# A change to a kernel

A Trainium2 kernel in raw Bass. Each change is traced through the code before it is run; then its result is given, and at the end why.

## The inputs

The reference program's inputs, by name, type and shape:

~~~text
L0_attn_input_states: float32 [4, 256, 256]
L0_attn_in_proj_w: float32 [10304, 256]
L0_attn_conv_w: float32 [6144, 1, 4]
L0_attn_conv_b: float32 [6144]
L0_attn_dt_bias: float32 [64]
L0_attn_A_log: float32 [64]
L0_attn_D: float32 [64]
L0_attn_norm_w: float32 [4096]
L0_attn_out_proj_w: float32 [256, 4096]
L0_ffn_Wr: float32 [32, 256]
L0_ffn_U: float32 [32, 256, 16]
L0_ffn_V: float32 [32, 16, 256]
L0_ffn_attr: float32 [32, 32]
L0_ffn_Wa: float32 [1, 32]
L1_attn_Wq: float32 [256, 256]
L1_attn_bq: float32 [256]
L1_attn_Wk: float32 [256, 256]
L1_attn_bk: float32 [256]
L1_attn_Wv: float32 [256, 256]
L1_attn_bv: float32 [256]
L1_attn_Wo: float32 [256, 256]
L1_attn_bo: float32 [256]
L1_ffn_w_gate: float32 [256, 1024]
L1_ffn_w_up: float32 [256, 1024]
L1_ffn_w_down: float32 [1024, 256]
~~~

## The kernel

This version passes the check below. Parts that the changes do not touch are left out, as marked.

~~~python
from contextlib import ExitStack
import concourse.bass as bass
from concourse import mybir
F32 = mybir.dt.float32
BF16 = mybir.dt.bfloat16
F16 = mybir.dt.float16
U32 = mybir.dt.uint32
ALU = mybir.AluOpType
ACT = mybir.ActivationFunctionType
AX = mybir.AxisListType
P = 128
TOK, BATCH, SEQ, EMB = 1024, 4, 256, 256
TT = TOK // P
KE = EMB // P
HALF = TOK // 2
HT = HALF // P
# ... lines 17 to 22 left out
EXPERTS, RANK = 32, 16
AH, AD = 16, 16
# ... lines 25 to 27 left out
X_SCALE, W_SCALE = 2048.0, 64.0
UNSCALE = 1.0 / (X_SCALE * W_SCALE)
def build(nc, t_in, out):
    ctx = ExitStack()
    with ctx:
        def sb(name, shape, dt=F32):
            return ctx.enter_context(nc.sbuf_tensor(name, shape, dt))
        def sem(name):
            return ctx.enter_context(nc.semaphore(name))
        bank = [ctx.enter_context(nc.psum_tensor(f"bank{i}", [P, 512], F32)) for i in range(8)]
        ident = sb("ident", [P, P])
# ... lines 39 to 47 left out
        expert_no = sb("expert_no", [P, EXPERTS])
# ... lines 49 to 54 left out
        dtr16 = sb("dtr16", [P, 2, KE, HEADS + EXPERTS], F16)
        w_a = sb("w_a", [P, EXPERTS])
        wqk16 = sb("wqk16", [P, 2, 2, KE, 4 * P], F16)
        wv16 = sb("wv16", [P, 2, KE, EMB], F16)
        wo = sb("wo", [P, 4, EMB])
# ... lines 60 to 62 left out
        bv = sb("bv_sb", [P, EMB])
        bo = sb("bo_sb", [P, EMB])
        x = sb("x_sb", [P, TT, EMB])
        xn = sb("xn", [P, TT, EMB])
        x16 = [sb(n, [P, KE, TOK], F16) for n in ("xh", "xl")]
        gff = sb("gff", [P, TT, EMB])
        s0 = sb("s0", [P, TT, EMB])
        s1 = sb("s1", [P, TT, EMB])
# ... lines 71 to 75 left out
        ssq = sb("ssq", [P, 2, HALF])
# ... lines 77 to 80 left out
        wring = sb("wring", [P, 4, 2, KE, P])
        wt16 = sb("wt16", [P, 2, 2, 2, KE, P], F16)
# ... lines 83 to 88 left out
        at = [0]
        def carve(n):
            at[0] += n
            return area[:, at[0] - n:at[0]]
        bt = [carve(TOK) for _ in range(2)]
        ct = [carve(TOK) for _ in range(2)]
        cv = [carve(HALF) for _ in range(2)]
        hs = carve(HALF)
        hT = [carve(HALF).rearrange("p (t c) -> p t c", t=HT) for _ in range(2)]
        sg = [carve(HALF) for _ in range(2)]
        yg = [carve(HALF) for _ in range(2)]
        sq = [carve(HALF) for _ in range(2)]
        r1 = carve(HALF).rearrange("p (t h i) -> p t h i", t=HT, h=4)
        e1 = carve(HALF).rearrange("p (t h i) -> p t h i", t=HT, h=4)
        e2 = carve(HALF).rearrange("p (t h i) -> p t h i", t=HT, h=4)
        ms = carve(HALF).rearrange("p (t h i) -> p t h i", t=HT, h=4)
        mc = carve(HALF).rearrange("p (t h i) -> p t h i", t=HT, h=4)
        early = at[0]
# ... lines 107 to 127 stand in the diff
        vb = carve(1024).rearrange("p (k h d) -> p k h d", k=2, h=AH)
        pr = [carve(512).rearrange("p (q k) -> p q k", q=2) for _ in range(2)]
        pn = [carve(512).rearrange("p (q k) -> p q k", q=2) for _ in range(2)]
        pT = [carve(512).rearrange("p (k q) -> p k q", k=2) for _ in range(2)]
        oT = carve(1024).rearrange("p (n q) -> p n q", n=4)
        nmx = carve(32).rearrange("p (h q) -> p h q", h=AH)
        den = carve(32).rearrange("p (q h) -> p q h", q=2)
        rden = carve(32).rearrange("p (q h) -> p q h", q=2)
        sgu = [carve(512) for _ in range(2)]
        wgu16 = carve(4096).bitcast(F16).rearrange("p (s a k m g c) -> p s a k m g c", s=2, a=2, k=KE, m=4, g=2)
        hm = s0[:, :, :].rearrange("p t e -> p (t e)").rearrange("p (m t) -> p m t", m=4)
        ha = dd[:, :, :].rearrange("p h i -> p (h i)").rearrange("p (m t) -> p m t", m=4)
        hk = gc[:, :, :, :].rearrange("p t g i -> p (t g i)").rearrange("p (m t) -> p m t", m=4)
        g1 = [carve(512) for _ in range(2)]
        cmpb = carve(1536).bitcast(BF16).rearrange("p (n t) -> p n t", n=6)
        wins = carve(1024).bitcast(BF16).rearrange("p (n t) -> p n t", n=4)
        assert at[0] <= AREA
# ... lines 145 to 150 left out
        aw = sb("aw", [P, EXPERTS])
# ... lines 152 to 159 left out
        pool_const = sem("pool_const")
# ... lines 161 to 163 left out
        xT_done = sem("xT_done")
# ... lines 165 to 168 left out
        sc_done = sem("sc_done")
        route_exp = sem("route_exp")
        hu_done = sem("hu_done")
        hug_ready = sem("hug_ready")
        huT_done = sem("huT_done")
        huT_ready = sem("huT_ready")
        moe_done = sem("moe_done")
        gff_ready = sem("gff_ready")
# ... lines 177 to 208 left out
        early16 = sem("early16")
        attn16 = sem("attn16")
        attn_hi = sem("attn_hi")
        cmp_done = sem("cmp_done")
        wins_ready = sem("wins_ready")
# ... lines 214 to 222 left out
        pT_done = sem("pT_done")
        pT_ready = sem("pT_ready")
        pv_done = sem("pv_done")
        pn_ready = sem("pn_ready")
# ... lines 227 to 233 stand in the diff
        hk_ready = sem("hk_ready")
        g1_ready = sem("g1_ready")
        y_ready = sem("y_ready")
        y_out = sem("y_out")
        chain = sem("chain")
        conv_step = sem("conv_step")
        rden_ready = sem("rden_ready")
        ff_step = sem("ff_step")
# ... lines 242 to 249 left out
        def _(sp_):
            sp_.dma_start(x[:, 0:HT, :], x_dram[:, 0:HT, :]).then_inc(x_in, 16)
            sp_.dma_start(x[:, HT:TT, :], x_dram[:, HT:TT, :]).then_inc(x_in, 16)
            for dst, name in ((ident, "ident"), (later, "later"), (chunk, "chunk"), (upto, "upto"), (diag, "diag"),
# ... lines 254 to 260 left out
            sp_.dma_start(dtr[:, :, HEADS:HEADS + EXPERTS], t_in["w_router"].rearrange("(k p) s -> p k s", p=P)).then_inc(const_in, 16)
            sp_.dma_start(w_a[:, :], t_in["w_a"].partition_broadcast(P)).then_inc(moe_in, 16)
            sp_.dma_start(attr.rearrange("p a b -> p (a b)"), t_in["attr"].partition_broadcast(P)).then_inc(moe_in, 16)
            sp_.dma_start(w_u.rearrange("p (k s) -> p k s", k=KE), t_in["w_u"].rearrange("(k p) s -> p k s", p=P)).then_inc(moe_in, 16)
            sp_.dma_start(w_v, t_in["w_v"].rearrange("(k p) e -> p k e", p=P)).then_inc(moe_in, 16)
            base = 2 * INTER
            for g in range(GROUPS):
# ... lines 268 to 272 left out
                if g == 3:
                    sp_.dma_start(w_out, t_in["w_out"].rearrange("(c p) e -> p c e", p=P)).then_inc(wout_in, 16)
                    sp_.dma_start(wv, t_in["wv"].rearrange("(k p) e -> p k e", p=P)).then_inc(wv_in, 16)
# ... lines 276 to 282 left out
            sp_.dma_start(big[:, 0:2048].rearrange("p (k c) -> p k c", k=KE),
                          t_in["w_gate"].rearrange("(k p) c -> p k c", p=P)).then_inc(ff_in, 16)
            sp_.dma_start(big[:, 2048:4096].rearrange("p (k c) -> p k c", k=KE),
# ... lines 286 to 288 left out
            for h in range(2):
                sp_.wait_ge(y_ready, 2 * h + 2)
                sp_.dma_start(out_dram[:, h * HT:(h + 1) * HT, :], s1[:, h * HT:(h + 1) * HT, :]).then_inc(y_out, 16)
            sp_.wait_ge(y_out, 32)
        @block.gpsimd
        def _(pool):
# ... lines 295 to 301 stand in the diff
            pool.memset(ssq[:, :, :], 0.0).then_inc(ssq_done, 1)
            pool.memset(mb[:, :, :, :, :], 0.0).then_inc(pool_const, 1)
            def hi_part(raw_slot, slot, landed):
                pool.wait_ge(w_in[raw_slot], landed)
                pool.tensor_tensor(wt16[:, slot, 0, :, :, :].rearrange("p a k c -> p (a k c)"),
                                   wring[:, raw_slot, :, :, :].rearrange("p a k c -> p (a k c)"),
                                   w_scale[:, :].broadcast_to([P, 2 * KE * P]), ALU.mult)\
                    .then_inc(wh_ready, 1)
            pool.wait_ge(pool_const, 3)
            hi_part(0, 0, 32)
            hi_part(1, 1, 32)
# ... lines 313 to 318 stand in the diff
                    pool.dma_start(wqk[:, i, k, :, 0:AD], t_in[name][k * P:(k + 1) * P, :].rearrange("p (h d) -> p h d", h=AH))\
                        .then_inc(attn_in, 16)
            for b, name in ((bq, "bq"), (bk, "bk")):
                for r in range(4):
# ... lines 323 to 329 left out
            pool.tensor_tensor(wqk16[:, 0, :, :, :].rearrange("p w k c -> p (w k c)"), wqk.rearrange("p w k h d -> p (w k h d)"),
                               w_scale[:, :].broadcast_to([P, 2 * KE * 4 * P]), ALU.mult).then_inc(attn_hi, 1)
            pool.wait_ge(wv_in, 16)
            pool.tensor_tensor(wv16[:, 0, :, :], wv, w_scale[:, :, None].broadcast_to([P, KE, EMB]), ALU.mult).then_inc(attn_hi, 1)
            for w in range(2, GROUPS + 2):
                pool.wait_ge(bcp_done, 4 * (w - 1))
                hi_part(w % 4, w % 2, 32 * (w // 4 + 1))
                if w >= GROUPS - 2:
                    pool.wait_ge(wout_in, 16)
                    c = slice((w - GROUPS + 2) * (CT // 4), (w - GROUPS + 3) * (CT // 4))
                    pool.tensor_tensor(w_out[:, c, :], w_out[:, c, :], norm_w[:, c, None].broadcast_to([P, CT // 4, EMB]), ALU.mult)\
                        .then_inc(pool_const, 1)
# ... lines 342 to 350 left out
            def m_last(half, p, n):
# ... lines 352 to 357 left out
                pool.tensor_tensor(mc, ms, d[:, None, :, :].broadcast_to([P, HT, 4, CS]), ALU.add).then_inc(m_ready, 1)
            def add_square(half, n, s):
                pool.wait_ge(sq_ready, n + 1)
                pool.wait_ge(ssq_done, n + 1)
                pool.tensor_tensor(ssq[:, half, :], ssq[:, half, :], sq[s % 2], ALU.add).then_inc(ssq_done, 1)
# ... lines 363 to 389 left out
            for half in range(2):
                body(half, 0, False)
                with pool.Fori(1, NJ - 1) as j:
                    body(half, j, False)
# ... lines 394 to 424 stand in the diff
            act.activation(sd[:, :], mv[:, :, 1], ACT.Sqrt, bias=eps_ln[:, :]).then_inc(act_step, 1)
            act.wait_ge(xT_done, 1)
            for i in range(4):
                act.activation(x16[0][:, i // 2, (i % 2) * HALF:(i % 2 + 1) * HALF], bank[i][:, :], ACT.Copy, scale=X_SCALE)\
# ... lines 429 to 432 left out
            act.activation(sp[1], sp[1], ACT.Exp, scale=-1.0).then_inc(act_step, 1)
# ... lines 434 to 436 left out
            act.activation(decay[:, :, :], sp[2], ACT.Ln).then_inc(act_step, 1)
            act.wait_ge(suffix_done, 1)
            act.activation(decay[:, :, :], bank[5][:, :], ACT.Exp).then_inc(decay_ready, 1)
# ... lines 440 to 453 stand in the diff
                    act.wait_ge(bc_silu, 4 * g + u - 1)
                tile = INTER // P + (u // 2) * GROUPS + g
                act.activation(cv[u % 2], bank[u][:, :], ACT.Identity, scale=conv_w[:, tile, TAPS - 1:TAPS],
                               bias=conv_b[:, tile:tile + 1]).then_inc(bc_tap, 1)
            def bc_silu_of(g, u):
                act.wait_ge(bc_conv, 4 * g + u + 1)
                dst = (bt, ct)[u // 2][g % 2]
                act.activation(dst[:, (u % 2) * HALF:(u % 2 + 1) * HALF], cv[u % 2], ACT.Silu).then_inc(bc_silu, 1)
            def g_blocks(g):
                act.wait_ge(g_done, g + 1)
                for i in range(2):
                    src = bank[4 + i][:, :].rearrange("p (t c) -> p t c", t=HT)
                    for q in range(4):
                        last = act.activation(gc[32 * q:32 * q + 32, i * HT:(i + 1) * HT, g, :],
                                              src[32 * q:32 * q + 32, :, 32 * q:32 * q + 32], ACT.Copy)
                last.then_inc(g_ready, 1)
            for g in range(GROUPS + 1):
                for u in range(4):
                    if g < GROUPS:
# ... lines 473 to 480 stand in the diff
                act.activation(cv[0], bank[0][:, :], ACT.Identity, scale=conv_w[:, bass.ds(c, 1), TAPS - 1],
                               bias=conv_b[:, bass.ds(c, 1)]).then_inc(tap_done, 1)
            def silu_gate(n, s):
                act.wait_ge(gate_done, n + 1)
                act.activation(sg[s % 2], bank[1][:, :], ACT.Silu, scale=UNSCALE).then_inc(sg_ready, 1)
            def silu_hidden(n):
                act.wait_ge(conv_done, n + 1)
                act.activation(hs, cv[0], ACT.Silu).then_inc(hs_ready, 1)
# ... lines 489 to 493 left out
            def place(n, q):
                act.wait_ge(m_ready, n + 1)
                if isinstance(n, int) and n == 0:
                    act.wait_ge(pool_const, 9)
                else:
                    act.wait_ge(y_done, 2 * n - 1)
                for r in range(4):
                    last = act.activation(mb[32 * r:32 * r + 32, q % 2, :, :, 32 * r:32 * r + 32],
                                          mc[32 * r:32 * r + 32, :, :, :], ACT.Copy)
# ... lines 503 to 538 left out
            act.activation(rstd[:, :], bank[0][:, 0:TT], ACT.Sqrt, scale=1.0 / INTER, bias=eps_rms[:, :]).then_inc(act_step, 1)
            act.wait_ge(dve_step, 4)
            act.activation(sd[:, :], mv[:, :, 1], ACT.Sqrt, bias=eps_ln[:, :]).then_inc(act_step, 1)
            act.wait_ge(xT_done, 2)
            for i in range(4):
                act.activation(x16[0][:, i // 2, (i % 2) * HALF:(i % 2 + 1) * HALF], bank[i][:, :], ACT.Copy, scale=X_SCALE)\
# ... lines 545 to 548 left out
            with act.Fori(0, 2) as hf:
                for gt in range(2):
                    b = u = 2 * hf + gt
                    for i in range(4):
                        act.wait_ge(qkv_done, 5 * b + i + 1)
                        for n in range(2):
                            last = act.activation((qT, kT)[i // 2][:, 2 * (i % 2) + n, :], bank[i % 3][:, n * SEQ:(n + 1) * SEQ],
                                                  ACT.Identity, scale=UNSCALE * (0.25, 1.0)[i // 2],
                                                  bias=(bq4, bk)[i // 2][:, 2 * (i % 2) + n:2 * (i % 2) + n + 1])
                        last.then_inc(qk_ready, 1)
                    for h in range(AH):
                        act.wait_ge(mx_ready, b * AH + h + 1)
                        if h >= 2:
                            act.wait_ge(pn_ready, b * AH + h - 1)
                        for q in range(2):
# ... lines 564 to 576 stand in the diff
                            .then_inc(oT_ready, 1)
                act.wait_ge(kept_used, 2 * hf + 2)
                for i in range(2):
                    act.activation(g1[i], bank[6 + i][:, :], ACT.Silu).then_inc(g1_ready, 1)
        @block.vector
        def _(dve):
            steps = [0]
            def link(ins):
                ins.then_inc(chain, 1)
                steps[0] += 1
                dve.wait_ge(chain, steps[0])
# ... lines 588 to 596 left out
            def lo_part(slot, raw_slot, w):
                dve.wait_ge(wh_ready, w + 1)
                dve.scalar_tensor_tensor(wt16[:, slot, 1, :, :, :].rearrange("p a k c -> p (a k c)"),
                                         wring[:, raw_slot, :, :, :].rearrange("p a k c -> p (a k c)"), W_SCALE,
                                         wt16[:, slot, 0, :, :, :].rearrange("p a k c -> p (a k c)"),
                                         ALU.mult, ALU.subtract).then_inc(wl_ready, 1)
            def split(hi, lo, raw):
                link(dve.tensor_scalar(hi, raw, W_SCALE, None, ALU.mult))
                return dve.scalar_tensor_tensor(lo, raw, W_SCALE, hi, ALU.mult, ALU.subtract)
            def x_lo(n):
                for i in range(4):
                    dve.wait_ge(xh_ready, 4 * n + i + 1)
                    d = (slice(None), i // 2, slice((i % 2) * HALF, (i % 2 + 1) * HALF))
                    dve.scalar_tensor_tensor(x16[1][d], bank[i][:, :], X_SCALE, x16[0][d], ALU.mult, ALU.subtract)\
                        .then_inc(x16_ready, 1)
            def ln_apply():
                link(dve.reciprocal(rstd[:, :], sd[:, :]))
                for t in range(TT):
                    dve.tensor_scalar(xn[:, t, :], x[:, t, :], mv[:, t, 0:1], rstd[:, t:t + 1],
                                      ALU.subtract, ALU.mult).then_inc(ln_tile, 1)
# ... lines 617 to 621 left out
            split(dtr16[:, 0, :, :], dtr16[:, 1, :, :], dtr).then_inc(early16, 1)
            link(dve.tensor_scalar(conv_w[:, :, :], conv_w[:, :, :], UNSCALE, None, ALU.mult))
            x_lo(0)
            dve.wait_ge(moe_in, 16 * 4)
            split(wu16[:, 0, :, :].rearrange("p k c -> p (k c)"), wu16[:, 1, :, :].rearrange("p k c -> p (k c)"), w_u)\
                .then_inc(early16, 1)
            dve.wait_ge(dt_done, 1)
            dve.scalar_tensor_tensor(sp[0], bank[4][:, :].rearrange("p (t h) -> p t h", t=TT), UNSCALE,
                                     dt_bias[:, None, :].broadcast_to([P, TT, HEADS]), ALU.mult, ALU.add).then_inc(dve_step, 1)
            dve.wait_ge(act_step, 3)
            dve.tensor_scalar(sp[2], sp[1], 1.0, None, ALU.add).then_inc(dve_step, 1)
            dve.wait_ge(dve_step, 3)
            link(dve.tensor_scalar(adt[:, :, :], sp[2], -1.0, 1e-30, ALU.add, ALU.max))
# ... lines 635 to 640 left out
            link(dve.tensor_tensor(dts[:, :, :], dts[:, :, :], adt[:, :, :], ALU.add))
            link(dve.scalar_tensor_tensor(dts[:, :, :], sp[0], 0.0, dts[:, :, :], ALU.max, ALU.add))
            link(dve.tensor_scalar(a_row[:, :], a_row[:, :], -1.0, None, ALU.mult))
            dve.tensor_tensor(adt[:, :, :], dts[:, :, :], a_row[:, None, :].broadcast_to([P, TT, HEADS]),
                              ALU.mult).then_inc(adt_ready, 1)
# ... lines 646 to 652 stand in the diff
            for t in range(TT):
                last = dve.max_index(topi[:, t, :], top[:, t, :], sc[:, t, :])
            link(last)
            dve.tensor_tensor(pe_, sc, top[:, :, 0:1].broadcast_to([P, TT, EXPERTS]), ALU.subtract)
            dve.wait_ge(moe_in, 16 * 4)
            link(dve.tensor_tensor(awt, attr, w_a[:, None, :].broadcast_to([P, EXPERTS, EXPERTS]), ALU.mult))
            link(dve.tensor_reduce(aw[:, :], awt, AX.X, ALU.add))
            link(dve.tensor_copy(topf[:, :, :], topi[:, :, :]))
            dve.tensor_copy(rsum[3][:, :], topf[:, :, 0]).then_inc(route_exp, 1)
            for i in range(2):
                last = dve.tensor_tensor(sel[i], expert_no[:, None, :].broadcast_to([P, TT, EXPERTS]),
                                         topf[:, :, i:i + 1].broadcast_to([P, TT, EXPERTS]), ALU.is_equal)
            link(last)
            link(dve.tensor_tensor(sel[0], sel[0], sel[1], ALU.add))
            dve.wait_ge(act_step, 7)
            link(dve.tensor_scalar(aw[:, :], aw[:, :], 1.0, None, ALU.add))
            link(dve.reciprocal(aw[:, :], aw[:, :]))
            link(dve.tensor_reduce(rsum[0][:, :], pe_, AX.X, ALU.add))
            link(dve.reciprocal(rsum[1][:, :], rsum[0][:, :]))
            link(dve.tensor_tensor(pe_, pe_, rsum[1][:, :, None].broadcast_to([P, TT, EXPERTS]), ALU.mult))
            link(dve.tensor_tensor(pe_, pe_, sel[0], ALU.mult))
            link(dve.tensor_reduce(rsum[0][:, :], pe_, AX.X, ALU.add))
            link(dve.tensor_scalar(rsum[0][:, :], rsum[0][:, :], 1e-8, None, ALU.add))
            link(dve.reciprocal(rsum[1][:, :], rsum[0][:, :]))
            link(dve.tensor_tensor(pe_, pe_, rsum[1][:, :, None].broadcast_to([P, TT, EXPERTS]), ALU.mult))
            link(dve.tensor_tensor(sel[1], pe_, aw[:, None, :].broadcast_to([P, TT, EXPERTS]), ALU.mult))
            link(dve.tensor_reduce(rsum[2][:, :], sel[1], AX.X, ALU.add))
# ... lines 680 to 689 stand in the diff
                s = src.rearrange("p (b t) -> p b t", b=2)
                for k in range(1, TAPS):
                    ins = dve.scalar_tensor_tensor(d[:, :, k:SEQ], s[:, :, 0:SEQ - k], w(TAPS - 1 - k),
                                                   d[:, :, k:SEQ], ALU.mult, ALU.add)
# ... lines 694 to 697 left out
            dve.scalar_tensor_tensor(wqk16[:, 1, :, :, :].rearrange("p w k c -> p (w k c)"), wqk.rearrange("p w k h d -> p (w k h d)"),
                                     W_SCALE, wqk16[:, 0, :, :, :].rearrange("p w k c -> p (w k c)"), ALU.mult, ALU.subtract)\
                .then_inc(attn16, 1)
            dve.scalar_tensor_tensor(wv16[:, 1, :, :], wv, W_SCALE, wv16[:, 0, :, :], ALU.mult, ALU.subtract).then_inc(attn16, 1)
            for g in range(GROUPS):
                for u in range(4):
                    if u == 3:
                        lo_part(g % 2, (g + 2) % 4, g + 2)
                    dve.wait_ge(bc_tap, 4 * g + u + 1)
# ... lines 707 to 712 stand in the diff
            def hidden_conv(c, n):
                dve.wait_ge(tap_done, n + 1)
                k = 0
                for ins in conv(cv[0], bank[0][:, :], lambda k: conv_w[:, bass.ds(c, 1), k], conv_done):
# ... lines 717 to 723 left out
            def m_middle(n, q, half):
                dve.wait_ge(e2d_ready, n + 1)
                dve.wait_ge(m_ready, n)
                dve.tensor_tensor(ms, e1, e2, ALU.add).then_inc(m_add, 1)
# ... lines 728 to 762 left out
            dve.wait_ge(gff_ready, TT)
            for t in range(TT):
                last = dve.scalar_tensor_tensor(s0[:, t, :], s0[:, t, :], rstd[:, t:t + 1], gff[:, t, :], ALU.mult, ALU.mult)
            link(last)
            link(dve.tensor_tensor(x[:, :, :], x[:, :, :], s0[:, :, :], ALU.add))
# ... lines 768 to 770 left out
            x_lo(1)
            dve.wait_ge(ff_in, 48)
            for a in range(2):
                raw = w_gu[:, a * 2048:(a + 1) * 2048]
# ... lines 775 to 781 stand in the diff
                    b = u = 2 * hf + gt
                    dve.wait_ge(qkv_done, 5 * b + 5)
                    for k in range(2):
                        last = dve.scalar_tensor_tensor(vb[:, k, :, 0:AD],
                                                        bank[1][:, k * EMB:(k + 1) * EMB].rearrange("p (h d) -> p h d", h=AH),
# ... lines 787 to 805 stand in the diff
                            dve.wait_ge(s_done, b * AH + h + 1)
                            dve.tensor_reduce(nmx[:, h, :], bank[h % 2][:, :].rearrange("p (q k) -> p q k", q=2),
                                              AX.X, ALU.max, negate=True).then_inc(mx_ready, 1)
# ... lines 809 to 820 stand in the diff
                        last = dve.tensor_tensor(s1[:, bass.ds(hf * HT + 2 * gt + q, 1), :].rearrange("p a e -> p (a e)"),
                                                 bank[q][:, 0:EMB], bo[:, :], ALU.add)
                    last.then_inc(s1_ready, 1)
                for i in range(2):
                    dve.wait_ge(g1_ready, 2 * hf + i + 1)
                    dve.wait_ge(s1_ready, 2 * hf + 2)
                    s = s1[:, bass.ds(hf * HT + 2 * i, 2), :]
                    dve.tensor_tensor(s, s, g1[i].rearrange("p (t e) -> p t e", t=2), ALU.mult).then_inc(fin_step, 1)
                    dve.wait_ge(fin_step, 2 * hf + i + 1)
                    dve.tensor_tensor(s, s, x[:, bass.ds(hf * HT + 2 * i, 2), :], ALU.add).then_inc(y_ready, 1)
        @block.tensor
        def _(pe):
            def ln_transposes(n):
                for t in range(TT):
                    pe.wait_ge(ln_tile, n * TT + t + 1)
                    for k in range(KE):
                        last = pe.transpose(bank[2 * k + t // HT][:, (t % HT) * P:(t % HT + 1) * P],
                                            xn[:, t, k * P:(k + 1) * P], ident[:, :])
                last.then_inc(xT_done, 1)
            pe.wait_ge(const_in, 16 * 16)
            ln_transposes(0)
            def product(dst, left, right):
                for k in range(KE):
                    for i, (a, b) in enumerate(((0, 0), (0, 1), (1, 0))):
                        last = pe.matmul(dst, left(a, k), right(b, k), start=(k == 0 and i == 0), stop=(k == KE - 1 and i == 2))
                return last
            def x_cols(c0, n):
                return lambda i, k: x16[i][:, k, c0:c0 + n] if isinstance(c0, int) else x16[i][:, k, bass.ds(c0, n)]
            pe.wait_ge(x16_ready, 4)
            pe.wait_ge(early16, 1)
            for t in range(TT):
# ... lines 852 to 882 stand in the diff
                pe.wait_ge(wl_ready, g + 1)
                if g >= 1:
                    pe.wait_ge(bc_conv, 4 * g + u - 3)
                product(bank[u][:, :], lambda i, k: wt16[:, g % 2, i, u // 2, k, :], x_cols((u % 2) * HALF, HALF)).then_inc(bcp_done, 1)
            def g_product(g):
                pe.wait_ge(bc_silu, 4 * g + 4)
                pe.wait_ge(g_ready, g)
                if g == 0:
                    pe.wait_ge(decay_ready, 1)
                for t in range(TT):
# ... lines 893 to 905 stand in the diff
                r = r1.rearrange("p t h i -> p (t h i)")
                pe.matmul(bank[4][:, :], later[:, :], r, start=True, stop=False)
                pe.matmul(bank[4][:, :].rearrange("p (a i) -> p a i", i=CS), ident_b[:, :],
                          future[:, None, :].broadcast_to([P, 16, CS]), start=False, stop=True)
                pe.matmul(bank[5][:, :], chunk[:, :], r, start=True, stop=True).then_inc(seg_done, 1)
            def project(i, s, half, done):
                product(bank[i][:, :], lambda part, k: wt16[:, s % 2, part, i, k, :], x_cols(half * HALF, HALF)).then_inc(done, 1)
# ... lines 913 to 920 left out
            def body(half, j, last_body):
                for s in range(4):
# ... lines 923 to 928 left out
                    for t in range(HT):
                        last = pe.transpose(bank[2][:, t * P:(t + 1) * P], hs[:, t * P:(t + 1) * P], ident[:, :])
# ... lines 931 to 955 left out
            def project_out(c, n, s):
                pe.wait_ge(yg_ready, n + 1)
                w = w_out[:, bass.ds(c, 1), :].rearrange("p a e -> p (a e)")
                for t in range(HT):
                    last = pe.matmul(bank[6 + t // 2][:, (t % 2) * EMB:(t % 2 + 1) * EMB], yg[s % 2][:, t * P:(t + 1) * P],
                                     w, start=False, stop=False, skip_group_check=True)
                last.then_inc(out_done, 1)
            pe.wait_ge(pool_const, 13)
# ... lines 964 to 978 left out
            with pe.Fori(0, 2) as hf:
                zero_sums()
                for gt in range(2):
# ... lines 982 to 992 stand in the diff
                            last = pe.matmul(bank[6 + t // 2][:, (t % 2) * EMB:(t % 2 + 1) * EMB], hk[:, m, t * P:(t + 1) * P],
                                             w_down[:, m, gt, :], start=False, stop=False, skip_group_check=True)
                        if m == 3:
                            last.then_inc(kept_used, 1)
                    def scores(h):
                        r, n = h % 4, h // 4
                        if h >= 2:
                            pe.wait_ge(p_ready, b * AH + h - 1)
# ... lines 1001 to 1004 left out
                    def turn(h):
                        pe.wait_ge(pn_ready, b * AH + h + 1)
                        if h >= 1:
                            pe.wait_ge(pT_ready, b * AH + h)
                        for k in range(2):
                            for q in range(2):
                                last = pe.transpose(bank[2][:, (2 * k + q) * P:(2 * k + q + 1) * P],
                                                    pn[h % 2][:, q, k * P:(k + 1) * P], ident[:, :])
                        last.then_inc(pT_done, 1)
                    def weigh(h):
                        r, n = h % 4, h // 4
                        if h == 8:
                            pe.wait_ge(hm_ready, 4 * u + 4)
                        pe.wait_ge(pT_ready, b * AH + h + 1)
# ... lines 1019 to 1022 left out
                    for i in range(4):
                        if i == 3:
                            pe.wait_ge(qk_ready, 4 * b + 1)
                        for n in range(2):
                            c0 = (2 * (i % 2) + n) * P
                            last = product(bank[i % 3][:, n * SEQ:(n + 1) * SEQ],
                                           lambda part, k: wqk16[:, part, i // 2, k, c0:c0 + P], x_cols(x0, SEQ))
                        last.then_inc(qkv_done, 1)
                    pe.wait_ge(qk_ready, 4 * b + 2)
                    for i in range(2):
                        last = product(bank[1][:, i * EMB:(i + 1) * EMB], x_cols(x0 + i * P, P), lambda part, k: wv16[:, part, k, :])
# ... lines 1034 to 1040 stand in the diff
                    for i in range(AH + 2):
# ... lines 1042 to 1048 stand in the diff
                            weigh(i - 2)
                        if i >= 15:
                            down(i - 15)
                    down(3)
                    for n in range(4):
                        if n % 2 == 0:
                            pe.wait_ge(oT_ready, 2 * b + n // 2 + 1)
                        for q in range(2):
                            last = pe.matmul(bank[q][:, 0:EMB], oT[:, n, q * P:(q + 1) * P], wo[:, n, :],
# ... lines 1058 to 1060 left out
                pe.wait_ge(g1_ready, 2 * hf + 2)
_F32_INS = {
    "x": (TOK, EMB), "w_in": (EMB, PROJ), "w_out": (INTER, EMB), "conv_w": (P, CONV_T, TAPS), "conv_b": (P, CONV_T),
    "norm_w": (P, CT), "dt_bias": (1, HEADS), "a_log": (1, HEADS), "d": (1, HEADS), "w_router": (EMB, EXPERTS),
    "w_a": (1, EXPERTS), "attr": (1, EXPERTS * EXPERTS), "w_u": (EMB, EXPERTS * RANK), "w_v": (EXPERTS * RANK, EMB),
    "wq": (EMB, EMB), "wk": (EMB, EMB), "wv": (EMB, EMB), "wo": (EMB, EMB), "bq": (4, AD, 4), "bk": (4, AD, 4),
    "bv": (1, EMB), "bo": (1, EMB), "w_gate": (EMB, FF), "w_up": (EMB, FF), "w_down": (FF, EMB),
}
_CONST_INS = {"ident": (P, P), "later": (P, P), "chunk": (P, P), "upto": (P, CS), "diag": (P, CS), "expert_no": (P, EXPERTS)}
_BF16_INS = {"future": (P, CS), "ident_b": (P, P)}
def kernel(**inputs):
# ... lines 1072 to 1079 left out
    data = {
        "x": a[m + "input_states"].reshape(TOK, EMB),
# ... lines 1082 to 1091 left out
        "attr": a[f + "attr"].reshape(1, EXPERTS * EXPERTS),
        "w_u": a[f + "U"].transpose(1, 0, 2).reshape(EMB, EXPERTS * RANK),
        "w_v": a[f + "V"].reshape(EXPERTS * RANK, EMB),
        "wq": a[q + "Wq"].T, "wk": a[q + "Wk"].T, "wv": a[q + "Wv"].T, "wo": a[q + "Wo"].T,
        "bq": a[q + "bq"].reshape(4, 4, AD).transpose(1, 2, 0),
        "bk": a[q + "bk"].reshape(4, 4, AD).transpose(1, 2, 0),
        "bv": a[q + "bv"].reshape(1, EMB), "bo": a[q + "bo"].reshape(1, EMB),
# ... lines 1099 to 1103 left out
    data["ident"] = (k == j).astype(np.float32)
# ... lines 1105 to 1108 left out
    data["expert_no"] = np.broadcast_to(np.arange(EXPERTS, dtype=np.float32), (P, EXPERTS))
# ... lines 1110 to 1117 left out
    out = nc.dram_tensor("out_dram", (TOK, EMB), F32, kind="ExternalOutput").ap()
    build(nc, aps, out)
    r = run(nc, [arrays], core_ids=[0])
    return r.results[0]["out_dram"].reshape(BATCH, SEQ, EMB)
~~~

## The check

Each version is built for the chip and then run in the instruction-level simulator with its race detector on. The run must end, and the outputs must be finite and agree with the reference within bounds. A version can fail by a data race, a semaphore race, a deadlock, NaN or inf, wrong values, a read of memory that it has not written, or a refusal by the build. The simulator fills memory that was never written with NaN and refuses most reads of bytes that still belong to an earlier tile. The race detector takes semaphore waits and drains, with what follows from them, as order. Queue order serves between TensorE's matmuls and transposes, except in the row-tile case below; on another engine it does not order a compute instruction's write after an earlier compute instruction's read, whatever the distance. It also counts as data races, when nothing orders them, two engines on one PSUM bank and 32-partition quadrant, reads included; two matmuls from different row tiles of one tiling mode into one bank and quadrant; and two Pool instructions in which different Q7 cores both read or both write the same 16 partitions, the cores being counted from each operand's start partition. A wait on an engine's compute instruction covers its earlier compute instructions. Most reads of SBUF or PSUM bytes last written under another tensor's name are refused, padding included.

## Change 1, to the kernel above

~~~diff
--- before.py
+++ after.py
@@ -107,21 +107,23 @@
         mb = carve(2 * HT * 4 * P).rearrange("p (s t h i) -> p s t h i", s=2, t=HT, h=4)
         assert at[0] <= AREA
         at[0] = 0
-        hug = [carve(512) for _ in range(2)]
-        huT = [carve(512) for _ in range(2)]
-        w_u = s1[:, 0:4, :].rearrange("p t e -> p (t e)")
-        wu16 = carve(KE * EXPERTS * RANK).bitcast(F16).rearrange("p (s k c) -> p s k c", s=2, k=KE)
         dtr = carve(KE * (HEADS + EXPERTS)).rearrange("p (k c) -> p k c", k=KE)
-        wv = s1[:, 4:6, :]
-        w_v = carve(4 * EMB).rearrange("p (k e) -> p k e", k=4)
         attr = carve(EXPERTS * EXPERTS).rearrange("p (a b) -> p a b", a=EXPERTS)
         awt = carve(EXPERTS * EXPERTS).rearrange("p (a b) -> p a b", a=EXPERTS)
         sp = [carve(TT * HEADS).rearrange("p (t h) -> p t h", t=TT) for _ in range(3)]
-        assert at[0] >= 4 * TOK + 3 * HALF
-        wqk = carve(2 * KE * 4 * P).rearrange("p (w k h d) -> p w k h d", w=2, k=KE, h=AH)
+        assert at[0] <= 4 * TOK
+        at[0] = 4 * TOK + 3 * HALF
+        hug = [carve(512) for _ in range(2)]
+        huT = [carve(512) for _ in range(2)]
+        w_v = carve(4 * EMB).rearrange("p (k e) -> p k e", k=4)
+        wu16 = carve(KE * EXPERTS * RANK).bitcast(F16).rearrange("p (s k c) -> p s k c", s=2, k=KE)
+        at[0] += HALF
         sc, pe_, sel0, sel1 = [carve(TT * EXPERTS).rearrange("p (t s) -> p t s", t=TT) for _ in range(4)]
         sel = [sel0, sel1]
         assert at[0] <= early
+        w_u = s1[:, 0:4, :].rearrange("p t e -> p (t e)")
+        wv = s1[:, 4:6, :]
+        wqk = xn[:, :, :].rearrange("p t e -> p (t e)").rearrange("p (w k h d) -> p w k h d", w=2, k=KE, h=AH)
         at[0] = 0
         qT = carve(1024).rearrange("p (n t) -> p n t", n=4)
         kT = carve(1024).rearrange("p (n t) -> p n t", n=4)
@@ -227,7 +229,7 @@
         oT_ready = sem("oT_ready")
         wo_done = sem("wo_done")
         s1_ready = sem("s1_ready")
-        gu_done = sem("gu_done")
+        gate_up_done = sem("gate_up_done")
         sgu_ready = sem("sgu_ready")
         hm_ready = sem("hm_ready")
         ha_ready = sem("ha_ready")
@@ -295,7 +297,6 @@
             pool.memset(ones[:, :], 1.0).then_inc(pool_const, 1)
             pool.memset(zeros[:, :], 0.0).then_inc(pool_const, 1)
             pool.memset(w_scale[:, :], W_SCALE).then_inc(pool_const, 1)
-            pool.memset(wqk, 0.0).then_inc(pool_const, 1)
             pool.memset(wo[:, :, :], 0.0).then_inc(pool_const, 1)
             pool.memset(bq[:, :], 0.0).then_inc(pool_const, 1)
             pool.memset(bk[:, :], 0.0).then_inc(pool_const, 1)
@@ -313,6 +314,8 @@
             pool.wait_ge(const_in, 16 * 16)
             pool.tensor_tensor(dd[:, :, :], diag[:, None, :].broadcast_to([P, HEADS, CS]),
                                d_row[:, :, None].broadcast_to([P, HEADS, CS]), ALU.mult).then_inc(pool_const, 1)
+            pool.wait_ge(xT_done, 1)
+            pool.memset(wqk, 0.0).then_inc(pool_const, 1)
             pool.wait_ge(pool_const, 9)
             for i, name in ((0, "wq"), (1, "wk")):
                 for k in range(KE):
@@ -394,31 +397,13 @@
                 body(half, NJ - 1, True)
             with pool.Fori(0, 2) as hf:
                 for gt in range(2):
-                    b = u = 2 * hf + gt
+                    b = 2 * hf + gt
                     for h in range(AH):
                         if h >= 2:
                             pool.wait_ge(pT_done, b * AH + h - 1)
                         pool.wait_ge(rden_ready, b * AH + h + 1)
                         pool.tensor_tensor(pn[h % 2], pr[h % 2], rden[:, :, h, None].broadcast_to([P, 2, SEQ]), ALU.mult)\
                             .then_inc(pn_ready, 1)
-                        w, c = [wins[:, i, :] for i in range(4)], [cmpb[:, i, :] for i in range(6)]
-                        if h == 9:
-                            pool.wait_ge(cmp_done, 6 * u + 3)
-                            pool.tensor_tensor(w[0], c[0], c[1], ALU.add)
-                            pool.tensor_tensor(w[1], c[2], c[0], ALU.subtract)
-                        if h == 10:
-                            pool.tensor_tensor(w[2], c[1], c[2], ALU.add).then_inc(ff_step, 1)
-                        if h == 11:
-                            pool.wait_ge(cmp_done, 6 * u + 5)
-                            pool.tensor_tensor(w[3], c[3], c[4], ALU.add).then_inc(ff_step, 1)
-                            pool.wait_ge(ff_step, 2 * u + 2)
-                            pool.tensor_tensor(w[0], w[0], c[3], ALU.add)
-                        if h == 12:
-                            pool.tensor_tensor(w[1], w[1], c[4], ALU.add)
-                            pool.wait_ge(cmp_done, 6 * u + 6)
-                            pool.tensor_tensor(w[2], c[5], w[2], ALU.subtract)
-                        if h == 13:
-                            pool.tensor_tensor(w[3], w[3], c[5], ALU.add).then_inc(wins_ready, 1)
         @block.scalar
         def _(act):
             act.wait_ge(dve_step, 1)
@@ -440,14 +425,6 @@
             act.wait_ge(route_exp, 1)
             act.activation(pe_, pe_, ACT.Exp).then_inc(act_step, 1)
             act.activation(aw[:, :], aw[:, :], ACT.Exp, scale=-1.0).then_inc(act_step, 1)
-            for t in range(TT):
-                act.wait_ge(huT_done, t + 1)
-                act.activation(huT[t % 2], bank[2 + t % 2][:, :], ACT.Copy).then_inc(huT_ready, 1)
-                if t >= 1:
-                    act.wait_ge(moe_done, t)
-                    act.activation(gff[:, t - 1, :], bank[6 + (t - 1) % 2][:, 0:EMB], ACT.Silu).then_inc(gff_ready, 1)
-            act.wait_ge(moe_done, TT)
-            act.activation(gff[:, TT - 1, :], bank[6 + (TT - 1) % 2][:, 0:EMB], ACT.Silu).then_inc(gff_ready, 1)
             def bc_first_tap(g, u):
                 act.wait_ge(bcp_done, 4 * g + u + 1)
                 if 4 * g + u >= 2:
@@ -473,8 +450,14 @@
                         bc_first_tap(g, u)
                     if (g, u) != (0, 0) and (g < GROUPS or u == 0):
                         bc_silu_of(g if u else g - 1, (u - 1) % 4)
+                    if g < TT and u == 1:
+                        act.wait_ge(huT_done, g + 1)
+                        act.activation(huT[g % 2], bank[7][:, :], ACT.Copy).then_inc(huT_ready, 1)
                 if g >= 1:
                     g_blocks(g - 1)
+                if g < TT:
+                    act.wait_ge(moe_done, g + 1)
+                    act.activation(gff[:, g, :], bank[6][:, 0:EMB], ACT.Silu).then_inc(gff_ready, 1)
             def first_tap(c, n):
                 act.wait_ge(hid_done, n + 1)
                 act.wait_ge(hs_ready, n)
@@ -564,13 +547,14 @@
                             last = act.activation(pr[h % 2][:, q, :], bank[h % 2][:, q * SEQ:(q + 1) * SEQ], ACT.Exp,
                                                   bias=nmx[:, h, q:q + 1], accum_out=den[:, q, h:h + 1])
                         last.then_inc(p_ready, 1)
-                        if h in (0, 2, 4, 6):
-                            act.wait_ge(gu_done, 4 * u + h // 2 + 1)
-                            act.activation(sgu[h // 2 % 2], bank[4][:, :], ACT.Silu, scale=UNSCALE).then_inc(sgu_ready, 1)
-                        if h in (2, 4, 6, 8):
-                            m = h // 2 - 1
+                        if h in (4, 5, 7, 8):
+                            m = (4, 5, 7, 8).index(h)
                             act.wait_ge(hm_ready, 4 * u + m + 1)
                             act.activation(ha[:, m, :], hm[:, m, :], ACT.Abs).then_inc(ha_ready, 1)
+                        if h in (0, 4):
+                            for m in (h // 2, h // 2 + 1):
+                                act.wait_ge(gate_up_done, 8 * u + 2 * h // 2 + m % 2 + 1)
+                                act.activation(sgu[m % 2], bank[4 + m % 2][:, :], ACT.Silu, scale=UNSCALE).then_inc(sgu_ready, 1)
                     for i in range(2):
                         act.wait_ge(pv_done, b * AH + 8 * i + 8)
                         act.activation(oT[:, 2 * i:2 * i + 2, :].rearrange("p n q -> p (n q)"), bank[3 + i][:, :], ACT.Copy)\
@@ -646,7 +630,7 @@
             lo_part(0, 0, 0)
             lo_part(1, 1, 1)
             dve.wait_ge(sc_done, 1)
-            link(dve.tensor_scalar(sc, bank[6][:, 0:TT * EXPERTS].rearrange("p (t s) -> p t s", t=TT), UNSCALE, None, ALU.mult))
+            link(dve.tensor_scalar(sc, bank[7][:, 0:TT * EXPERTS].rearrange("p (t s) -> p t s", t=TT), UNSCALE, None, ALU.mult))
             for t in range(TT):
                 last = dve.max(top[:, t, :], sc[:, t, :])
             link(last)
@@ -680,10 +664,10 @@
             link(dve.tensor_scalar(rsum[2][:, :], rsum[2][:, :], 0.2, 0.9, ALU.mult, ALU.add))
             link(dve.tensor_scalar(rsum[2][:, :], rsum[2][:, :], UNSCALE, None, ALU.mult))
             link(dve.tensor_tensor(pe_, pe_, rsum[2][:, :, None].broadcast_to([P, TT, EXPERTS]), ALU.mult))
-            for t in range(TT):
+            def weigh_experts(t):
                 dve.wait_ge(hu_done, t + 1)
                 dve.tensor_tensor(hug[t % 2].rearrange("p (s r) -> p s r", s=EXPERTS),
-                                  bank[t % 2][:, :].rearrange("p (s r) -> p s r", s=EXPERTS),
+                                  bank[6][:, :].rearrange("p (s r) -> p s r", s=EXPERTS),
                                   pe_[:, t, :, None].broadcast_to([P, EXPERTS, RANK]), ALU.mult).then_inc(hug_ready, 1)
             def conv(dst, src, w, last_sem):
                 d = dst.rearrange("p (b t) -> p b t", b=2)
@@ -707,6 +691,8 @@
                     tile = INTER // P + (u // 2) * GROUPS + g
                     for ins in conv(cv[u % 2], bank[u][:, :], lambda k: conv_w[:, tile, k:k + 1], bc_conv):
                         link(ins)
+                    if u == 0:
+                        weigh_experts(g)
             def transposed(n, s):
                 dve.wait_ge(t_done, n + 1)
                 dve.tensor_copy(hT[s % 2], bank[2][:, :].rearrange("p (t c) -> p t c", t=HT)).then_inc(hT_ready, 1)
@@ -775,7 +761,8 @@
                 hi, lo = [wgu16[:, i, a, :, :, :, :].rearrange("p k m g c -> p (k m g c)") for i in range(2)]
                 split(hi, lo, raw).then_inc(ff16, 1)
             link(dve.memset(vb, 0.0))
-            pairs, cmp_at = [(0, 1), (0, 2), (1, 2), (0, 3), (1, 3), (2, 3)], (5, 7, 8, 9, 10, 11)
+            pairs = [(0, 1), (0, 2), (1, 2), (0, 3), (1, 3), (2, 3)]
+            w, c = [wins[:, i, :] for i in range(4)], [cmpb[:, i, :] for i in range(6)]
             keep = ((2.0, ALU.is_ge), (1.0, ALU.is_ge), (0.0, ALU.is_ge), (1.0, ALU.is_le))
             with dve.Fori(0, 2) as hf:
                 for gt in range(2):
@@ -787,19 +774,33 @@
                                                                    UNSCALE, bv[:, :].rearrange("p (h d) -> p h d", h=AH), ALU.mult, ALU.add)
                     last.then_inc(v_ready, 1)
                     def feed_forward(h):
-                        if h in (0, 2, 4, 6):
-                            m = h // 2
-                            dve.wait_ge(sgu_ready, 4 * u + m + 1)
-                            dve.scalar_tensor_tensor(hm[:, m, :], bank[5][:, :], UNSCALE, sgu[m % 2], ALU.mult, ALU.mult)\
+                        if h in (2, 3, 6, 7):
+                            m = (2, 3, 6, 7).index(h)
+                            dve.wait_ge(gate_up_done, 8 * u + 4 * (m // 2) + 3 + m % 2)
+                            dve.scalar_tensor_tensor(hm[:, m, :], bank[4 + m % 2][:, :], UNSCALE, sgu[m % 2], ALU.mult, ALU.mult)\
                                 .then_inc(hm_ready, 1)
-                        if h in cmp_at:
-                            i = cmp_at.index(h)
-                            dve.wait_ge(ha_ready, 4 * u + pairs[i][1] + 1)
-                            dve.tensor_tensor(cmpb[:, i, :], ha[:, pairs[i][0], :], ha[:, pairs[i][1], :], ALU.is_ge)                                .then_inc(cmp_done, 1)
+                        for i in range(6):
+                            if h == (5, 8, 9, 9, 10, 10)[i]:
+                                dve.wait_ge(ha_ready, 4 * u + pairs[i][1] + 1)
+                                dve.tensor_tensor(c[i], ha[:, pairs[i][0], :], ha[:, pairs[i][1], :], ALU.is_ge).then_inc(cmp_done, 1)
+                        if h == 11:
+                            dve.wait_ge(cmp_done, 6 * u + 6)
+                            dve.tensor_tensor(w[0], c[0], c[1], ALU.add)
+                            dve.tensor_tensor(w[1], c[2], c[0], ALU.subtract)
+                            dve.tensor_tensor(w[2], c[1], c[2], ALU.add).then_inc(ff_step, 1)
+                        if h == 12:
+                            dve.wait_ge(ff_step, 2 * u + 1)
+                            dve.tensor_tensor(w[0], w[0], c[3], ALU.add)
+                            dve.tensor_tensor(w[1], w[1], c[4], ALU.add)
+                            dve.tensor_tensor(w[3], c[3], c[4], ALU.add).then_inc(ff_step, 1)
+                        if h == 13:
+                            dve.wait_ge(ff_step, 2 * u + 2)
+                            dve.tensor_tensor(w[2], c[5], w[2], ALU.subtract)
+                            dve.tensor_tensor(w[3], w[3], c[5], ALU.add).then_inc(wins_ready, 1)
                         if h in (14, 15):
                             dve.wait_ge(wins_ready, u + 1)
                             for m in (2 * h - 28, 2 * h - 27):
-                                dve.scalar_tensor_tensor(hk[:, m, :], wins[:, m, :], keep[m][0], hm[:, m, :], keep[m][1], ALU.mult)\
+                                dve.scalar_tensor_tensor(hk[:, m, :], w[m], keep[m][0], hm[:, m, :], keep[m][1], ALU.mult)\
                                     .then_inc(hk_ready, 1)
                     for h in range(AH + 2):
                         if h < AH:
@@ -809,12 +810,12 @@
                         if h >= 2:
                             dve.wait_ge(pT_done, b * AH + h - 1)
                             dve.tensor_copy(pT[h % 2].rearrange("p k q -> p (k q)"), bank[2][:, :]).then_inc(pT_ready, 1)
-                        if h > 6:
+                        if h > 7:
                             feed_forward(h)
                         if h < AH:
                             dve.wait_ge(p_ready, b * AH + h + 1)
                             dve.reciprocal(rden[:, :, h], den[:, :, h]).then_inc(rden_ready, 1)
-                        if h <= 6:
+                        if h <= 7:
                             feed_forward(h)
                     dve.wait_ge(wo_done, b + 1)
                     for q in range(2):
@@ -852,31 +853,24 @@
                 last = product(bank[4][:, t * HEADS:(t + 1) * HEADS], x_cols(t * P, P), lambda i, k: dtr16[:, i, k, 0:HEADS])
             last.then_inc(dt_done, 1)
             for t in range(TT):
-                last = product(bank[6][:, t * EXPERTS:(t + 1) * EXPERTS], x_cols(t * P, P),
+                last = product(bank[7][:, t * EXPERTS:(t + 1) * EXPERTS], x_cols(t * P, P),
                                lambda i, k: dtr16[:, i, k, HEADS:HEADS + EXPERTS])
             last.then_inc(sc_done, 1)
             pe.wait_ge(adt_ready, 1)
             pe.matmul(bank[5][:, :], later[:, :], adt[:, :, :].rearrange("p t h -> p (t h)"), start=True, stop=True)\
                 .then_inc(suffix_done, 1)
             def expert_up(t):
-                product(bank[t % 2][:, :], x_cols(t * P, P), lambda i, k: wu16[:, i, k, :]).then_inc(hu_done, 1)
-            pe.wait_ge(early16, 2)
-            expert_up(0)
-            expert_up(1)
-            for t in range(TT):
+                pe.wait_ge(gff_ready, t)
+                product(bank[6][:, :], x_cols(t * P, P), lambda i, k: wu16[:, i, k, :]).then_inc(hu_done, 1)
+            def expert_turn(t):
                 pe.wait_ge(hug_ready, t + 1)
-                if t >= 2:
-                    pe.wait_ge(huT_ready, t - 1)
                 for c in range(4):
-                    last = pe.transpose(bank[2 + t % 2][:, c * P:(c + 1) * P], hug[t % 2][:, c * P:(c + 1) * P], ident[:, :])
+                    last = pe.transpose(bank[7][:, c * P:(c + 1) * P], hug[t % 2][:, c * P:(c + 1) * P], ident[:, :])
                 last.then_inc(huT_done, 1)
-                if t + 2 < TT:
-                    expert_up(t + 2)
+            def expert_down(t):
                 pe.wait_ge(huT_ready, t + 1)
-                if t >= 2:
-                    pe.wait_ge(gff_ready, t - 1)
                 for c in range(4):
-                    last = pe.matmul(bank[6 + t % 2][:, 0:EMB], huT[t % 2][:, c * P:(c + 1) * P], w_v[:, c, :],
+                    last = pe.matmul(bank[6][:, 0:EMB], huT[t % 2][:, c * P:(c + 1) * P], w_v[:, c, :],
                                      start=(c == 0), stop=(c == 3))
                 last.then_inc(moe_done, 1)
             def bc_project(g, u):
@@ -893,13 +887,20 @@
                     last = pe.matmul(bank[4 + t // HT][:, (t % HT) * P:(t % HT + 1) * P], bt[g % 2][:, t * P:(t + 1) * P],
                                      ct[g % 2][:, t * P:(t + 1) * P], start=True, stop=True)
                 last.then_inc(g_done, 1)
-            pe.wait_ge(gff_ready, TT)
             for g in range(GROUPS + 1):
                 if g < GROUPS:
-                    for u in range(4):
-                        bc_project(g, u)
+                    bc_project(g, 0)
+                    if g == 0:
+                        pe.wait_ge(early16, 2)
+                    expert_up(g)
+                    bc_project(g, 1)
+                    bc_project(g, 2)
+                    expert_turn(g)
+                    bc_project(g, 3)
                 if g >= 1:
                     g_product(g - 1)
+                if g < TT:
+                    expert_down(g)
             def segments(n):
                 pe.wait_ge(r1_ready, n + 1)
                 pe.wait_ge(exp_done, n)
@@ -982,11 +983,12 @@
                     b = u = 2 * hf + gt
                     x0 = hf * HALF + gt * SEQ
                     def up(m, part):
-                        if part == 0 and m >= 1:
-                            pe.wait_ge(hm_ready, 4 * u + m)
-                        last = product(bank[4 + part][:, :], lambda i, k: wgu16[:, i, part, k, m, gt, :], x_cols(hf * HALF, HALF))
                         if part == 1:
-                            last.then_inc(gu_done, 1)
+                            pe.wait_ge(sgu_ready, 4 * u + m + 1)
+                        elif m >= 2:
+                            pe.wait_ge(hm_ready, 4 * u + m - 1)
+                        product(bank[4 + m % 2][:, :], lambda i, k: wgu16[:, i, part, k, m, gt, :], x_cols(hf * HALF, HALF))\
+                            .then_inc(gate_up_done, 1)
                     def down(m):
                         pe.wait_ge(hk_ready, 4 * u + m + 1)
                         for t in range(HT):
@@ -1034,7 +1036,7 @@
                     last.then_inc(qkv_done, 1)
                     pe.wait_ge(ff16, 2)
                     up(0, 0)
-                    up(0, 1)
+                    up(1, 0)
                     pe.wait_ge(qk_ready, 4 * b + 4)
                     scores(0)
                     pe.wait_ge(v_ready, b + 1)
@@ -1042,7 +1044,7 @@
                         if i + 1 < AH:
                             scores(i + 1)
                         if 1 <= i <= 6:
-                            up((i + 1) // 2, (i + 1) % 2)
+                            up(*((0, 1), (1, 1), (2, 0), (3, 0), (2, 1), (3, 1))[i - 1])
                         if 1 <= i <= AH:
                             turn(i - 1)
                         if i >= 2:
~~~

### Trace

1. Inventory, in diff order.
   - Carve: `dtr`, `attr`, `awt`, `sp` at the bottom of the area; `hug`, `huT`, `w_v`, `wu16` from `4 * TOK + 3 * HALF`; a gap; `sc`, `pe_`, `sel`; `wqk` becomes a view of `xn`.
   - `gu_done` renamed `gate_up_done`.
   - Pool: `memset(wqk)` moved behind `xT_done` 1; the comparison sums leave Pool.
   - ScalarE: the expert loop moves into the group loop (banks 7 and 6); `Abs` and `sgu` get new heads.
   - VectorE: `sc` from bank 7, `weigh_experts` from bank 6 after u == 0; `hm` at heads 2, 3, 6, 7; comparisons and sums on VectorE.
   - TensorE: scores to bank 7; `expert_up/turn/down` inside the group loop; `up` alternates banks 4 and 5 by m.

2. Area sums, in floats. The bank 4 view `(t h)` of 512 with TT=8 gives HEADS=64. `dtr` 192 + `attr` 1024 + `awt` 1024 + `sp` 1536 = 3776, at most 4096. Then `hug` 5632..6656, `huT` ..7680, `w_v` ..8704, `wu16` ..9728 (1024 floats = 2048 F16 = 2·2·512), gap ..10240, four of 256 ..11264. `early` is 12288, so the asserts hold.

3. What overlaps what? `bt`/`ct` fill 0..4096, over `dtr`, `attr`, `awt`, `sp`. ScalarE writes `bt` only after `bc_conv` 1, which VectorE reaches after all routing reads and after `act_step` 7, so ScalarE's own reads are covered too. `cv` and `hs` (4096..5632) meet nothing early. `hug` lies on `hT`, `huT` on `sg`, `w_v` on `yg`, `wu16` on `sq`. The gap is exactly `r1` (9728..10240). `pe_` (10496..10752) lies on `e1`.

4. Can `pe_` be overwritten while `weigh_experts(7)` still reads it? Pool reaches its body after `hi_part` for w=9, behind `bcp_done` 32. That is `bc_project(7, 3)`, issued after `expert_turn(7)`, which waits `hug_ready` 8. TensorE then waits `bc_silu` 32 in `g_product(7)`, so `seg_done` work follows as well. `hT` and `sg` writers wait `t_done` and `gate_done`, later TensorE increments that cover the reads of `hug` and `huT`. `yg` and `sq` are fed by those results. Closed as far as the printed lines reach.

5. `wqk` on `xn`: 2048 floats each, d=32. Readers of `xn` are the transposes; their last increments `xT_done`, for which Pool waits. VectorE's `xn` writes come before through `ln_tile`. Names agree, being one tensor. `pool_const`: ones, zeros, w_scale, wo, bq, bk, mb, dd, wqk = 9; the wait for 3 still covers w_scale, and four `w_out` steps make 13. The DMAs follow the wait for 9. Does Pool hang? `xT_done` needs `ln_tile` and `const_in`; the printed lines need nothing later from Pool. Before the second `ln_apply`, VectorE has read `wqk16[:, 0]`, Pool's product; the wait for it is in left-out lines, unchanged. `ln_apply` begins with a `link`, whose wait covers VectorE's own read of `wqk`.

6. Banks 6 and 7 in the group loop, with GROUPS=8 (`gc` has 2048 floats = 8·8·32) equal to TT.
   - Bank 7: VectorE reads scores before `hug_ready` 1, then `expert_turn(0)` writes. For t=4, `expert_down(3)` waited `huT_ready` 4, so ScalarE's bank 7 read is done.
   - Bank 6: `expert_up(4)` waits `gff_ready` 4; `weigh_experts(4)` waits `hu_done` 5; `expert_down(4)` waits `huT_ready` 5, downstream of `hug_ready` 5.
   - `hug[t % 2]` is rewritten after `hu_done` t+1, queued behind the transposes of t-2. `huT` likewise behind `huT_done`.

7. The removed `pe.wait_ge(gff_ready, TT)`: does the later zeroing of banks 6 and 7 race with ScalarE's last `gff` read? ScalarE reads it in trip 7, then in trip 8 does `bc_silu_of(7, 3)`, raising `bc_silu` to 32. `g_product(7)` waits 32, so the read is covered.

8. Deadlock in the group loop, trip g. TensorE before `expert_turn(g)` needs `bc_conv` 4g-1 at most, all from the previous trip. VectorE does conv u=0, then weigh needs `hu_done` g+1, issued before `bc_project(g, 1)`. ScalarE at u=1 gives `bc_tap` 4g+2 before waiting `huT_done` g+1. `lo_part` at u=3 needs `bcp_done` 4g+4 through Pool; `bc_project(g, 3)` needs only `bc_conv` 4g. `g_product(g-1)` needs `bc_silu` 4g, given at u=0 of trip g; then `expert_down(g)`, then `gff`. At g=0, `early16` 2 comes from VectorE before routing. No cycle.

9. Feed-forward counts. TensorE order: (0,0) 1, (1,0) 2, (0,1) 3, (1,1) 4, (2,0) 5, (3,0) 6, (2,1) 7, (3,1) 8. ScalarE: h=0 waits 8u+1, 8u+2; h=4 gives `2 * h // 2` = 4, so 8u+5, 8u+6. VectorE: m=0..3 wait 3, 4, 7, 8. All match. Part 1 overwrites its bank after `sgu_ready` 4u+m+1, which also makes `sgu` visible to VectorE through TensorE. Part 0 of m=2,3 waits `hm_ready` 4u+1, 4u+2, freeing bank and `sgu` slot.

10. Bank 4 also holds attention output (`bank[3 + i]`). `weigh(8)` waits `hm_ready` 4u+4, when both banks have been read. The next `up(0, 0)` follows `oT_ready` 2b+2; the next `up(1, 0)` follows that `hm_ready` wait. Closed.

11. Deadlock across heads. At i=3 `up(2, 0)` needs hm 1, from VectorE h=2, which needs `s_done` 3, `pT_done` 1, count 3, all by i=1. At i=4 `up(3, 0)` needs hm 2, from h=3, all by i=2. ScalarE h=4 needs counts 5 and 6, i=3 and i=4. At i=5 `up(2, 1)` needs `sgu` 3, from ScalarE h=4. VectorE h=6 and h=7 need counts 7 and 8, at i=5 and 6. `Abs` m=2 at h=7 needs hm 3, from h=6; m=3 at h=8 needs hm 4, from h=7. VectorE h=9 needs `ha_ready` 4, from ScalarE h=8, whose `mx_ready` was given at VectorE h=8. It drains.

12. Sums on VectorE. h=11 waits `cmp_done` 6u+6; h=12 waits `ff_step` 2u+1, h=13 2u+2, h=14 `wins_ready` u+1. The Trainium skill's VectorE page warns that a same-engine read after write needs a semaphore; every dependent pair here has one. w0=c0+c1+c3, w1=c2-c0+c4, w2=c5-(c1+c2), w3=c3+c4+c5 are the old formulas. In the next u, rewrites of `c` lie behind `wins_ready`, of `w` behind `wo_done`. Names `w` and `c` at function level are shadowed by parameters in `conv`, `lo_part` and `hidden_conv`. Operands are SBUF bf16 or fp32, one PSUM input at most.

13. Forecast: no fault found. The riskiest new access is the reuse of bank 6 after the group loop, closed by `bc_silu` 32 in `g_product(7)`; next is `wqk` on `xn`, closed by `pool.wait_ge(xT_done, 1)`. The remaining risk is in left-out users of `xn`, `e1` and `pool_const`. A pass is expected.

Verdict before the run: it passes the check (chance of passing: 86 in 100).

### Result

The version passed the check.

## Why change 1 passed

A near version failed with a data race:

~~~text
PsumBankConflict: PSUM bank conflict (core 0): PE WRITE(bank6) and the earlier DVE READ(bank6) both use PSUM bank 6, partitions 0-31, and nothing orders them: the earlier instruction is DVE instruction #51 and engine PE is only synchronized with DVE instructions through #49.
Prior Instruction I-2124 : DVE TensorScalarPtr wait:S[sc_done]>=1 out=[dt.float32@area_set+10240:[[16384, 128], [1, 256]]] in=[dt.float32@bank6_set:[[512, 128], [1, 256]], 0.00000762939453125] op0=AluOpType.mult reverse0=False op1=AluOpType.bypass reverse1=False apply_transpose=False is_tensor_scalar_addr=False is_scalar_tensor_tensor=False is_tensor_tensor_scan=False negate_second_output=False  update:S[chain]++1
[cut]
~~~

From that version to this one:

~~~diff
--- before.py
+++ after.py
@@ -631,5 +631,5 @@
             lo_part(1, 1, 1)
             dve.wait_ge(sc_done, 1)
-            link(dve.tensor_scalar(sc, bank[6][:, 0:TT * EXPERTS].rearrange("p (t s) -> p t s", t=TT), UNSCALE, None, ALU.mult))
+            link(dve.tensor_scalar(sc, bank[7][:, 0:TT * EXPERTS].rearrange("p (t s) -> p t s", t=TT), UNSCALE, None, ALU.mult))
             for t in range(TT):
                 last = dve.max(top[:, t, :], sc[:, t, :])
@@ -854,5 +854,5 @@
             last.then_inc(dt_done, 1)
             for t in range(TT):
-                last = product(bank[6][:, t * EXPERTS:(t + 1) * EXPERTS], x_cols(t * P, P),
+                last = product(bank[7][:, t * EXPERTS:(t + 1) * EXPERTS], x_cols(t * P, P),
                                lambda i, k: dtr16[:, i, k, HEADS:HEADS + EXPERTS])
             last.then_inc(sc_done, 1)
~~~

The tightest place is `expert_up(0)`, the first product the group loop puts into bank 6. Its waits are `pe.wait_ge(early16, 2)`, `pe.wait_ge(gff_ready, t)` with t = 0, and the `wl_ready` 1 of `bc_project(0, 0)`. The wait for `gff_ready` 0 asks for nothing, and VectorE gives the other two before its score read, where its order is `lo_part(0, 0, 0)`, `lo_part(1, 1, 1)`, then the `tensor_scalar` into `sc`. The near version kept the scores in bank 6. Its message names that read, #51 with `wait:S[sc_done]>=1`, and says PE knows VectorE only through #49. That is likely `lo_part(0, 0, 0)`, and the unnamed PE write is likely `expert_up(0)`. The removed loop had put expert products 0 and 1 into banks 0 and 1, and wrote bank 6 only after `huT_ready`.

Here scores and read use bank 7. Its next writer is `expert_turn(0)`, behind `pe.wait_ge(hug_ready, t + 1)`. `weigh_experts(0)` gives that increment after the linked score read, so the read is covered. Bank 6 has no earlier reader in the printed lines.

The rule, stated by the check and by the message, is that two engines on one PSUM bank and quadrant need an order. The Trainium skill's PSUM page reports the collision as a hardware error on trn2. The near version's race on a chip is not run.

The trace in hindsight. The forecast was right. Step 6 decided it: bank 7's score read comes before `hug_ready` 1, for which `expert_turn(0)` waits. It did not say that `expert_up(0)` has no wait reaching the score read, and step 13 ranked the reuse of bank 6 after the loop as riskiest instead. Steps 4, 5 and 10 rest partly on left-out lines: the writers over `pe_` and `sq`, the wait before the low part of `wqk16`, and the body of `weigh`. The simulator pass settles these for the simulator, and with them the doubts left in step 13 over `xn`, `e1` and `pool_const`.

To carry over. When work is moved earlier in one engine's queue and takes over a PSUM bank, find the last reader or writer of that bank on another engine and check that the first new write has a wait that covers it, such as one on that instruction or on a later compute instruction of its engine.
